# A change to a kernel

A Trainium2 kernel in raw Bass. Each change is traced through the code before it is run; then its result is given, and at the end why.

## The inputs

From the reference program:

~~~python
kernel_name = 'mk_perceiver_d1_seqx_r8_52d259'
~~~

The reference program's inputs, by name, type and shape:

~~~text
x: float32 [16, 32, 128]
ctx_1024: float32 [16, 512, 128]
mask_BxS2_bf1: bool [16, 512]
L0_xattn_ln1_s: float32 [128]
L0_xattn_ln1_b: float32 [128]
L0_xattn_lnc_s: float32 [128]
L0_xattn_lnc_b: float32 [128]
L0_xattn_Wq: float32 [128, 1024]
L0_xattn_Wkv: float32 [128, 2048]
L0_xattn_null_kv: float32 [2, 64]
L0_xattn_Wo: float32 [1024, 128]
L0_xattn_lno_s: float32 [128]
L0_xattn_lno_b: float32 [128]
L0_attn_w_qkv: float32 [128, 384]
L0_attn_b_qkv: float32 [384]
L0_attn_w_out: float32 [128, 128]
L0_attn_b_out: float32 [128]
L0_ffn_gate_w: float32 [128, 8]
L0_ffn_dense_1_w: float32 [8, 512, 128]
L0_ffn_dense_1_b: float32 [8, 512]
L0_ffn_dense_2_w: float32 [8, 128, 256]
L0_ffn_dense_2_b: float32 [8, 128]
~~~

## The kernel

This version passes the check below. Parts that the changes do not touch are left out, as marked.

~~~python
from contextlib import ExitStack
import concourse.bass as bass
from concourse import mybir
ALU = mybir.AluOpType
ACT = mybir.ActivationFunctionType
AX = mybir.AxisListType
F32 = mybir.dt.float32
I32 = mybir.dt.int32
BF16 = mybir.dt.bfloat16
U8 = mybir.dt.uint8
P = 128
B, N, C = 16, 32, 128
M = 512
H, D = 16, 64
GB = P // N
G = B // GB
T = M // P
HG = H // GB
KC = H * D // P
LD = C // 16
LR = 32 // LD
LJ = N + 1
PADS = 64 - N
E = 8
EB = 4
BODY_STEPS = 59
POOL_STEPS = 28
SCALE = H ** -0.5
BIG = 3e38
MAGIC = 0x5F3759DF
V_LN1S, V_LN1B, V_LNCS, V_LNCB, V_BQ, V_BK, V_BV, V_NK, V_NV = range(9)
V_B1 = 9
V_N = V_B1 + E * 4
K_ID, K_R, K_V, K_N = 0, P, P + LR, 2 * P + LR
K_IOTA = K_N
K_COLS = K_N + E
def at(t, i):
    return t[i] if isinstance(i, int) else t[bass.ds(i, 1)].squeeze(0)
def col(t, i):
    return t[:, i] if isinstance(i, int) else t[:, bass.ds(i, 1)].squeeze(1)
class Chain:
    def __init__(self, eng, sem):
        self.eng, self.sem, self.n, self.base = eng, sem, 0, 0
    def link(self, ins):
        ins.then_inc(self.sem, 1)
        self.n += 1
        self.eng.wait_ge(self.sem, self.base + self.n)
    def loop(self, it, per_body):
        self.start = self.n
        self.base = it * per_body
        self.per_body = per_body
    def end(self, times):
        assert self.n - self.start == self.per_body, (self.n - self.start, self.per_body)
        self.n += (times - 1) * self.per_body
        self.base = 0
def inv_sqrt(eng, link, tmp, out, var, eps, n, stt):
    v, a = (t[:, 0:n] for t in tmp)
    link(eng.tensor_scalar(v, var, eps, None, ALU.add))
    link(eng.tensor_scalar(out.bitcast(I32), v.bitcast(I32), -0.5, float(MAGIC), ALU.mult, ALU.add))
    for _ in range(3):
        link(eng.tensor_tensor(a, out, out, ALU.mult))
        if stt:
            link(eng.scalar_tensor_tensor(a, a, -0.5, v, ALU.mult, ALU.mult))
            link(eng.scalar_tensor_tensor(out, a, 1.5, out, ALU.add, ALU.mult))
        else:
            link(eng.tensor_tensor(a, a, v, ALU.mult))
            link(eng.tensor_scalar(a, a, -0.5, 1.5, ALU.mult, ALU.add))
            link(eng.tensor_tensor(out, out, a, ALU.mult))
def perceiver(nc, x, ctx_in, mask, vec, rows, const, wqT, wkT, wvT, wv, wo, wqkv, wout, gate, w1, w2, b2, out):
    with ExitStack() as ctx:
        def sb(name, shape, dt=F32):
            return ctx.enter_context(nc.sbuf_tensor(name, shape, dt))
        def ps(name, shape=(P, 512)):
            return ctx.enter_context(nc.psum_tensor(name, list(shape), F32))
        def sem(name):
            return ctx.enter_context(nc.semaphore(name))
        X = sb("X", [P, G, C])
        VEC = sb("VEC", [P, V_N])
        ROWS = sb("ROWS", [P, 3, C])
        CON = sb("CON", [P, K_COLS])
# ... lines 81 to 89 left out
        CTX = sb("CTX", [P, B, T, C])
        MK8 = sb("MK8", [P, B, M], U8)
        MB = sb("MB", [P, 2, M], BF16)
        A = sb("A", [P, H, C])
        Bm = sb("Bm", [P, H, C])
        U = sb("U", [P, P])
        NVW = sb("NVW", [P, C])
# ... lines 97 to 101 left out
        SNR = sb("SNR", [P, B, N])
        rowtmp = sb("rowtmp", [P, G, C])
        NC = sb("NC", [P, GB, T, C])
        cnT = sb("cnT", [P, 2, M])
        QK = sb("QK", [P, GB, H, N])
        SM = sb("SM", [P, GB, HG, M])
        PT = sb("PT", [P, T, M])
        AC = sb("AC", [P, H, P])
        PNR = sb("PNR", [P, GB, N])
        PNT = sb("PNT", [P, P])
        OUT1 = sb("OUT1", [P, C])
# ... lines 113 to 125 left out
        xrs = sb("xrs", [P, G])
        nt_v = sb("nt_v", [P, GB * T])
        nt_a = sb("nt_a", [P, GB * T])
        cn_v = sb("cn_v", [P, 2 * T])
        cn_a = sb("cn_a", [P, 2 * T])
        y1 = sb("y1", [P, C])
        xg = sb("xg", [P, C])
        xgT = sb("xgT", [P, P])
        XR = sb("XR", [P, GB, LR, N])
        qT = sb("qT", [P, P])
        kTe = sb("kTe", [P, GB, LJ])
        Kbd = sb("Kbd", [P, GB, LR, LJ])
        Vbd = sb("Vbd", [P, GB, C])
        SL = sb("SL", [P, 16, LJ])
        PL = sb("PL", [P, 16, N])
        PLT = sb("PLT", [P, 4, P])
        lmax = sb("lmax", [P, 16])
# ... lines 143 to 166 left out
        pA, pC = ps("pA"), ps("pC")
        pM = [ps("pM0"), ps("pM1")]
        ld_x, ld_vec, ld_con, ld_rows = sem("ld_x"), sem("ld_vec"), sem("ld_con"), sem("ld_rows")
        ld_wq, ld_wk, ld_wvT, ld_wv, ld_wo = sem("ld_wq"), sem("ld_wk"), sem("ld_wvT"), sem("ld_wv"), sem("ld_wo")
        ld_ctx = [sem(f"ld_ctx{g}") for g in range(G)]
        ld_mask = sem("ld_mask")
        ld_loc, ld_wl = sem("ld_loc"), sem("ld_wl")
        ld_e = [sem(f"ld_e{i}") for i in range(EB)]
        dve_step, act_step, pool_step, pe_step = sem("dve_step"), sem("act_step"), sem("pool_step"), sem("pe_step")
        moments_ready = sem("moments_ready")
        inv_ready = sem("inv_ready")
        mask_copied = sem("mask_copied")
        mask_ready = sem("mask_ready")
        wait_passed = {e.engine: sem(f"wait_passed_{n}") for n, e in
                       (("dve", nc.vector), ("pe", nc.tensor), ("pool", nc.gpsimd))}
        blk_zero = sem("blk_zero")
        x_normed, xT_ready, xT_copied = sem("x_normed"), sem("xT_ready"), sem("xT_copied")
# ... lines 184 to 192 left out
        probs_normed = sem("probs_normed")
        probsT_ready, pt_copied = sem("probsT_ready"), sem("pt_copied")
        pv_ready, ac_copied, pnT_ready = sem("pv_ready"), sem("ac_copied"), sem("pnT_ready")
        out_ready, out_copied = sem("out_ready"), sem("out_copied")
        l_xn, l_xT, l_xTc = sem("l_xn"), sem("l_xT"), sem("l_xTc")
        l_q, l_k, l_v = sem("l_q"), sem("l_k"), sem("l_v")
        l_qc, l_kc, l_vc = sem("l_qc"), sem("l_kc"), sem("l_vc")
        l_s, l_sub, l_exp, l_p, l_pT, l_pTc = (sem("l_s"), sem("l_sub"), sem("l_exp"), sem("l_p"), sem("l_pT"),
                                               sem("l_pTc"))
        l_s1 = sem("l_s1")
        l_o, l_oc, l_y, l_yc = sem("l_o"), sem("l_oc"), sem("l_y"), sem("l_yc")
        f_n, f_T, f_Tc, f_g, f_gd, f_ge, f_w, f_wT, f_wTc, f_b, f_bc = (
            sem(f"f_{n}") for n in ("n", "T", "Tc", "g", "gd", "ge", "w", "wT", "wTc", "b", "bc"))
        e_h, e_hc, e_sg, e_hT, e_y, e_yc = (sem(f"e_{n}") for n in ("h", "hc", "sg", "hT", "y", "yc"))
        x1_ready, x2_ready, st_out = sem("x1_ready"), sem("x2_ready"), sem("st_out")
        def passed(eng, i):
            if not isinstance(i, int):
                eng.sem_inc(wait_passed[eng.engine], 1)
# ... lines 211 to 213 left out
        def _(sp):
            sp.dma_start(X[:, :, :], x.rearrange("(g p) c -> p g c", p=P)).then_inc(ld_x, 16)
            sp.dma_start(VEC[:, :], vec).then_inc(ld_vec, 16)
            sp.dma_start(CON[:, :], const).then_inc(ld_con, 16)
            sp.dma_start(WqT[:, :, :], wqT.rearrange("(k p) c -> p k c", p=P)).then_inc(ld_wq, 16)
            sp.dma_start(WkT[:, :, :], wkT.rearrange("(k p) c -> p k c", p=P)).then_inc(ld_wk, 16)
            for g in range(G):
                sp.dma_start(CTX[:, GB * g:GB * (g + 1), :, :],
                             ctx_in[GB * g * M:GB * (g + 1) * M, :].rearrange("(b p t) c -> p b t c", p=P, t=T)
                             ).then_inc(ld_ctx[g], 16)
                if g == 0:
                    sp.dma_start(Wv[:, :], wv).then_inc(ld_wv, 16)
                    sp.dma_start(WvT[:, :, :], wvT.rearrange("(k p) c -> p k c", p=P)).then_inc(ld_wvT, 16)
                    sp.dma_start(Wo[:, :, :], wo.rearrange("(k p) c -> p k c", p=P)).then_inc(ld_wo, 16)
            sp.dma_start(ROWS[:, :, :], rows.broadcast_to([P, 3, C])).then_inc(ld_rows, 16)
            sp.dma_start(Wqkv[:, :], wqkv).then_inc(ld_loc, 16)
            sp.dma_start(Wout[:, :], wout).then_inc(ld_loc, 16)
            sp.dma_start(Gate[:, :], gate).then_inc(ld_loc, 16)
            sp.dma_start(B2[:, :], b2).then_inc(ld_loc, 16)
            for e in range(E):
                if e >= EB:
                    sp.wait_ge(e_y, e - EB + 1)
                sp.dma_start(W1s[e % EB][:, :, :, :], w1[e]).then_inc(ld_e[e % EB], 16)
                sp.dma_start(W2s[e % EB][:, :, :], w2[e]).then_inc(ld_e[e % EB], 16)
            sp.wait_ge(e_yc, E + 1)
            sp.dma_start(out.rearrange("(g p) c -> p g c", p=P), X[:, :, :]).then_inc(st_out, 16)
            sp.wait_ge(st_out, 16)
        @block.gpsimd
        def _(pool):
            pool.memset(NKblk[:, :], 0.0).then_inc(blk_zero, 1)
            pool.memset(NVblk[:, :], 0.0).then_inc(blk_zero, 1)
            pool.memset(PNR[:, :, :], 0.0).then_inc(blk_zero, 1)
            def mask_bias(b, k):
                pool.tensor_copy(MB[:, k, :], col(MK8, b)).then_inc(mask_copied, 1)
                pool.wait_ge(mask_copied, b + 1)
                passed(pool, b)
                pool.tensor_scalar(MB[:, k, :], MB[:, k, :], BIG, -BIG, ALU.mult, ALU.add).then_inc(mask_ready, 1)
            ch = Chain(pool, pool_step)
            def link(ins):
                ch.link(ins)
                passed(pool, ch.base)
            def ctx_inv(k, pairs):
                c = slice(k * T, (k + 2) * T)
                pool.wait_ge(moments_ready, pairs)
                passed(pool, pairs)
                inv_sqrt(pool, link, (cn_v, cn_a), crs[:, c], cmv[:, c, 1], 1e-6, 2 * T, False)
                pool.sem_inc(inv_ready, 1)
            pool.wait_ge(ld_mask, 16)
            mask_bias(0, 0)
            mask_bias(1, 1)
            ctx_inv(0, 1)
            ctx_inv(2, 2)
            def masks(b):
                for k in range(2):
                    pool.wait_ge(masked, (b + k - 1) * HG)
                    mask_bias(b + k, k)
            with pool.Fori(0, G - 1) as it:
                ch.loop(it, POOL_STEPS)
                for k in range(0, GB, 2):
                    masks(it * GB + k + 2)
                    ctx_inv(k, it * 2 + k // 2 + 3)
            ch.end(G - 1)
            masks((G - 1) * GB + 2)
        @block.scalar
        def _(act):
            act.dma_start(MK8[:, :, :].rearrange("p b m -> p (b m)"), mask.broadcast_to([P, B * M])).then_inc(ld_mask, 16)
            def copy_cT(b, k, first=False):
                act.wait_ge(cT_ready, b + 1)
                if not first:
                    act.wait_ge(scores_ready, b * HG - HG)
                act.activation(cnT[:, k % 2, :], pC[:, :], ACT.Identity, bias=VEC[:, V_LNCB:V_LNCB + 1],
                               scale=VEC[:, V_LNCS:V_LNCS + 1]).then_inc(cT_copied, 1)
            def copy_qk(g, first=False):
                for q in range(HG):
                    act.wait_ge(qk_ready, g * HG + q + 1)
                    if q == 0 and not first:
                        act.wait_ge(scores_ready, g * GB * HG)
                    act.copy(QK[:, :, GB * q:GB * (q + 1), :].rearrange("p k h i -> p h k i"),
                             pM[q % 2][:, :].rearrange("p (h k i) -> p h k i", h=GB, k=GB)).then_inc(qk_copied, 1)
            def exps(b, k):
                act.wait_ge(shift_ready, b + 1)
                act.activation(pn[:, k, :], snm[:, k, :], ACT.Exp).then_inc(exp_done, 1)
                for q in range(HG):
                    act.activation(SM[:, k, q, :], SM[:, k, q, :], ACT.Exp, bias=negm[:, k, q:q + 1],
                                   scale=SCALE, accum_out=rsum[:, k, q:q + 1]).then_inc(exp_done, 1)
            def copy_pT(b, tiles, first=False):
                for t in tiles:
                    act.wait_ge(probsT_ready, b * T + t + 1)
                    if t == 0 and not first:
                        act.wait_ge(pv_ready, b)
                    act.copy(PT[:, t, :], pP[t % 2][:, :]).then_inc(pt_copied, 1)
            def copy_ac(b, k, reads=None):
                act.wait_ge(pv_ready, b + 1)
                if reads is not None:
                    act.wait_ge(out_ready, reads)
                act.activation(AC[:, :, N * k:N * k + N], pA[:, :].rearrange("p (h i) -> p h i", h=H), ACT.Identity,
                               bias=VEC[:, V_LNCB:V_LNCB + 1], scale=VEC[:, V_LNCS:V_LNCS + 1]).then_inc(ac_copied, 1)
            def copy_out(g):
                act.wait_ge(out_ready, g + 1)
                act.copy(OUT1[:, :], pC[:, 0:C]).then_inc(out_copied, 1)
            def copy_xgT(g):
                act.wait_ge(l_xT, g + 1)
                act.copy(xgT[:, :], pC[:, 0:P])
                act.copy(XR[:, :, :, :], pC[:, 0:P].rearrange("p (b i) -> p b i", b=GB).unsqueeze(2)
                         .broadcast_to([P, GB, LR, N])).then_inc(l_xTc, 1)
            def local_exp(g):
                act.wait_ge(l_sub, g + 1)
                act.activation(SL[:, :, :], SL[:, :, :], ACT.Exp).then_inc(l_exp, 1)
            def copy_plT(g):
                act.wait_ge(l_pT, g + 1)
                act.copy(PLT[:, :, :].rearrange("p a b -> p (a b)"), pM[0][:, :]).then_inc(l_pTc, 1)
            def copy_heads(W, q, done):
                for e in range(2):
                    ins = act.copy(W[:, 4 * q + e:4 * q + 4:2, :],
                                   (pP, pS)[q % 2][e][:, 0:2 * C].rearrange("p (a c) -> p a c", a=2))
                ins.then_inc(done, 1)
# ... lines 330 to 334 left out
            act.wait_ge(sn_ready, 1)
            act.copy(sn_pad[:, :], pM[0][:, :]).then_inc(sn_copied, 1)
            copy_qk(0, True)
            for q in range(H // 4):
# ... lines 339 to 347 left out
            def body(it, first=False, last=False):
                for k in range(GB):
                    b = it * GB + k
                    if not (first and k == 0):
                        copy_ac(b - 1, (k - 1) % GB, it if k == 1 and not first else None)
                    if k == 2 and not first:
                        copy_xgT(it - 1)
                    if not (last and k == GB - 1):
                        exps(b + 1, (k + 1) % GB)
                    if k == 0 and not first:
                        copy_out(it - 1)
                    if k == 1 and not last:
                        copy_qk(it + 1)
                    copy_pT(b, (0, 1), first and k == 0)
                    if not (last and k > 0):
                        copy_cT(b + 3, k + 1)
                    if k == 3 and not first:
                        copy_plT(it - 1)
                    copy_pT(b, (2, 3))
                    if k == 2 and not first:
                        local_exp(it - 1)
            body(0, first=True)
            with act.Fori(1, G - 1) as it:
                body(it)
            body(G - 1, last=True)
            copy_ac(B - 1, GB - 1)
            for stage in (copy_out, copy_xgT, local_exp, copy_plT):
                stage(G - 1)
            act.wait_ge(f_T, 1)
            act.copy(fnT[:, :], pC[:, :]).then_inc(f_Tc, 1)
            act.wait_ge(f_gd, 1)
            act.activation(gp2[:, :], gd[:, :], ACT.Exp).then_inc(f_ge, 1)
            act.wait_ge(f_wT, 1)
            act.copy(gwT[:, :], pP[1][0:E, :]).then_inc(f_wTc, 1)
            with act.Fori(0, E) as e:
                for i in range(2):
                    act.wait_ge(e_hc, e * 2 + i + 3)
                    act.activation(hs[:, i, :], hg[:, i, :], ACT.Gelu_apprx_sigmoid).then_inc(e_sg, 1)
        @block.tensor
        def _(pe):
            def head_products(L, R, q, done):
                for a in range(2):
                    for e in range(2):
                        ins = pe.matmul((pP, pS)[q % 2][e][:, a * C:(a + 1) * C], L[64 * e:64 * e + 64, 2 * q + a, :],
                                        R[64 * e:64 * e + 64, 2 * q + a, :], start=True, stop=True)
                ins.then_inc(done, 1)
# ... lines 394 to 409 left out
            pe.wait_ge(u_copied, 1)
            pe.matmul(pM[0][:, :], U[:, :], xnT[:, :], start=True, stop=True).then_inc(sn_ready, 1)
            def qk(g, first=False):
                for q in range(HG):
                    if not (first and q < 2):
                        pe.wait_ge(qk_copied, g * HG + q - 1)
                    for h in range(4):
                        ins = pe.matmul(pM[q % 2][:, h * P:(h + 1) * P], A[:, 4 * q + h, :],
                                        xnT[:, bass.ds(g * P, P)], start=True, stop=True)
                    ins.then_inc(qk_ready, 1)
            def ctx_T(b, k, first=False):
                pe.wait_ge(ctx_normed, b + 1)
                if not first:
                    pe.wait_ge(cT_copied, b)
                for t in range(T):
                    ins = pe.transpose(pC[:, t * P:(t + 1) * P], NC[:, k, t, :], ident)
                ins.then_inc(cT_ready, 1)
            def scores(b, k, g, first=False):
                pe.wait_ge(cT_copied, b + 1)
                if k == 0:
                    pe.wait_ge(qk_copied, g * HG + HG)
                for q in range(HG):
                    if not (first and q < 2):
                        pe.wait_ge(masked, b * HG + q - 1)
                    pe.matmul(pS[q % 2][:, :], QK[:, k, 4 * q:4 * q + 4, :].rearrange("p h i -> p (h i)"),
                              cnT[:, k % 2, :], start=True, stop=True).then_inc(scores_ready, 1)
            def probs_T(b, k, t, first=False):
                if t == 0:
                    pe.wait_ge(probs_normed, b * HG + HG)
                if not (first and t < 2):
                    pe.wait_ge(pt_copied, b * T + t - 1)
                for q in range(HG):
                    ins = pe.transpose(pP[t % 2][:, q * P:(q + 1) * P], SM[:, k, q, t * P:(t + 1) * P], ident)
                ins.then_inc(probsT_ready, 1)
            def pv(b, k, t, first=False):
                if t == 0 and not first:
                    pe.wait_ge(ac_copied, b)
                pe.wait_ge(pt_copied, b * T + t + 1)
                ins = pe.matmul(pA[:, :], NC[:, k, t, :], PT[:, t, :], start=(t == 0), stop=(t == T - 1))
                if t == T - 1:
                    ins.then_inc(pv_ready, 1)
# ... lines 451 to 475 left out
            def project(g, contexts):
                pe.wait_ge(cT_copied, contexts)
                pe.wait_ge(pnT_ready, g + 1)
                pe.wait_ge(ac_copied, g * GB + GB)
                for h in range(H):
                    pe.matmul(pC[:, 0:C], AC[:, h, :], Bm[:, h, :], start=(h == 0), stop=False)
                pe.matmul(pC[:, 0:C], PNT[:, :], NVW[:, :], start=False, stop=True).then_inc(out_ready, 1)
            def local_T(g, contexts):
                pe.wait_ge(cT_copied, contexts)
                pe.wait_ge(l_xn, g + 1)
                pe.transpose(pC[:, 0:P], xg[:, :], ident).then_inc(l_xT, 1)
            def local_qkv(g):
                pe.wait_ge(l_xTc, g + 1)
                pe.matmul(pM[0][:, 0:P], Wqkv[:, 0:C], xgT[:, :], start=True, stop=True)
                pe.matmul(pM[0][:, P:2 * P], Wqkv[:, C:2 * C], xgT[:, :], start=True, stop=True).then_inc(l_k, 1)
                for b in range(GB):
                    ins = pe.matmul(pM[1][:, b * C:(b + 1) * C], XR[:, b, :, :].rearrange("p r i -> p (r i)"),
                                    Wqkv[:, 2 * C:3 * C], start=True, stop=True)
                ins.then_inc(l_v, 1)
            def local_scores(g):
                pe.wait_ge(l_kc, g + 1)
                pe.wait_ge(l_vc, g + 1)
                passed(pe, g)
                for half in range(2):
                    for b in range(GB):
                        for bank in range(2):
                            r = 2 * bank + half
                            ins = pe.matmul(pM[bank][N * b:N * b + N, half * LR * LJ:(half + 1) * LR * LJ],
                                            qT[32 * r:32 * r + 32, N * b:N * b + N],
                                            Kbd[32 * r:32 * r + 32, b, :, :].rearrange("p r j -> p (r j)"),
                                            start=True, stop=True)
                    ins.then_inc(l_s1, 1)
                    if half == 0:
                        pe.wait_ge(l_s1, g * 2 + 1)
                        passed(pe, g)
            def local_pT(g):
                pe.wait_ge(l_p, g + 1)
                for r in range(4):
                    ins = pe.transpose(pM[0][:, r * P:(r + 1) * P],
                                       PL[:, 4 * r:4 * r + 4, :].rearrange("p h j -> p (h j)"), ident)
                ins.then_inc(l_pT, 1)
            def local_pv(g):
                pe.wait_ge(l_pTc, g + 1)
                passed(pe, g)
                for b in range(GB):
                    for r in range(4):
                        ins = pe.matmul(pM[1][32 * r:32 * r + 32, N * b:N * b + N], Vbd[:, b, 32 * r:32 * r + 32],
                                        PLT[:, r, N * b:N * b + N], start=True, stop=True)
                ins.then_inc(l_o, 1)
            def local_out(g):
                pe.wait_ge(l_oc, g + 1)
                pe.matmul(pM[1][:, P:2 * P], oT[:, :], Wout[:, :], start=True, stop=True).then_inc(l_y, 1)
            def body(it, first=False, last=False):
                for k in range(GB):
                    b = it * GB + k
                    if not (last and k >= GB - 2):
                        scores(b + 2, (k + 2) % GB, it + (k + 2) // GB)
                    if k == 0 and not first:
                        project(it - 1, b + 3)
                    if k == 1 and not last:
                        qk(it + 1)
                    if k == 2 and not first:
                        local_qkv(it - 1)
                    probs_T(b, k, 0, first and k == 0)
                    probs_T(b, k, 1, first and k == 0)
                    if not (last and k > 0):
                        if k == 0 and not first:
                            pe.wait_ge(out_copied, it)
                        if k == 2 and not first:
                            pe.wait_ge(l_xTc, it)
                        ctx_T(b + 3, (k + 3) % GB)
                    if k == 3 and not first:
                        local_pT(it - 1)
                    probs_T(b, k, 2)
                    pv(b, k, 0, first and k == 0)
                    probs_T(b, k, 3)
                    if k == 3 and not first:
                        local_pv(it - 1)
                    pv(b, k, 1)
                    pv(b, k, 2)
                    if k == 2 and not first:
                        local_scores(it - 1)
                    if k == 3 and not first:
                        local_out(it - 1)
                    pv(b, k, 3)
                    if k == 1 and not first:
                        local_T(it - 1, B if last else b + 4)
            pe.wait_ge(ld_loc, 64)
            body(0, first=True)
            with pe.Fori(1, G - 1) as it:
                body(it)
            body(G - 1, last=True)
            project(G - 1, B)
# ... lines 569 to 588 left out
            def hidden(e, s, loads):
                pe.wait_ge(ld_e[s], loads)
                for i in range(2):
                    pe.wait_ge(e_hc, e * 2 + i + 1)
                    for v in range(2):
                        ins = pe.matmul((pS, pP)[i][v][:, :], W1s[s][:, v, i, :], fnT[:, :], start=True, stop=True)
                    ins.then_inc(e_h, 1)
            def down(e, s):
                pe.wait_ge(e_hT, e * 2 + 2)
                pe.wait_ge(e_yc, e + 1)
                for g in range(G):
                    for i in range(2):
                        ins = pe.matmul(pA[:, g * C:(g + 1) * C], hT[:, i, g * P:(g + 1) * P], W2s[s][:, i, :],
                                        start=(i == 0), stop=(i == 1))
                ins.then_inc(e_y, 1)
# ... lines 604 to 610 left out
        def _(dve):
            ch = Chain(dve, dve_step)
            link = ch.link
            def norm_rows(dst, src, eps, n):
                passed(dve, ch.base)
                for g in range(n):
                    ins = dve.bn_stats(xstat[:, g, :], src(g))
                link(ins)
                passed(dve, ch.base)
                for g in range(n):
                    ins = dve.bn_aggr(xmv[:, g, :], xstat[:, g, :])
                link(ins)
                inv_sqrt(dve, link, (nt_v, nt_a), xrs[:, 0:n], xmv[:, 0:n, 1], eps, n, True)
                for g in range(n):
                    ins = dve.tensor_scalar(dst(g), src(g), xmv[:, g, 0:1], xrs[:, g:g + 1], ALU.subtract, ALU.mult)
                return ins
            def place(blk, src, done):
                for e in range(2):
                    for kp in range(2):
                        start = kp * 192 + 32 * e
                        ins = dve.tensor_copy(blk[64 * e:64 * e + 64, start:start + 3 * 257 + 1:257], src(e, kp))
                ins.then_inc(done, 1)
# ... lines 633 to 636 left out
            link(norm_rows(lambda g: rowtmp[:, g, :], lambda g: X[:, g, :], 1e-5, G))
            norm_rows(lambda g: rowtmp[:, g, :], lambda g: rowtmp[:, g, :], 1e-6, G).then_inc(x_normed, 1)
            def ctx_stats(g, k):
                passed(dve, g)
                for t in range(T):
                    src = CTX[:, GB * g + k, t, :] if isinstance(g, int) else col(CTX, g * GB + k)[:, t, :]
                    ins = dve.bn_stats(cstat[:, k * T + t, :], src)
                return ins
            def ctx_moments(g, k):
                ctx_stats(g, k)
                link(ctx_stats(g, k + 1))
                passed(dve, ch.base)
                for i in range(k * T, (k + 2) * T):
                    ins = dve.bn_aggr(cmv[:, i, :], cstat[:, i, :])
                ins.then_inc(moments_ready, 1)
            def ctx_apply(g, k):
                for t in range(T):
                    src = CTX[:, GB * g + k, t, :] if isinstance(g, int) else col(CTX, g * GB + k)[:, t, :]
                    n = k * T + t
                    ins = dve.tensor_scalar(NC[:, k, t, :], src, cmv[:, n, 0:1], crs[:, n:n + 1], ALU.subtract, ALU.mult)
                ins.then_inc(ctx_normed, 1)
            dve.wait_ge(xT_ready, 1)
            dve.tensor_scalar(xnT[:, :], pM[1][:, :], VEC[:, V_LN1S:V_LN1S + 1], VEC[:, V_LN1B:V_LN1B + 1],
                              ALU.mult, ALU.add).then_inc(xT_copied, 1)
            dve.wait_ge(vb_ready, 1)
            link(dve.tensor_scalar(nvk[:, :], pA[:, 0:KC], -1.0, VEC[:, V_NV:V_NV + 1], ALU.mult, ALU.add))
# ... lines 663 to 671 left out
            link(dve.transpose(SNR[:, :, :].rearrange("p b g -> p (b g)"), sn_pad[:, :]))
            def mask_max(b, k):
                dve.wait_ge(mask_ready, b + 1)
                for q in range(HG):
                    dve.wait_ge(scores_ready, b * HG + q + 1)
                    passed(dve, b)
                    ins = dve.tensor_tensor_reduce(SM[:, k, q, :], pS[q % 2][:, :], MB[:, k % 2, :], 1.0, -BIG,
                                                   ALU.add, ALU.max, mrow[:, k, q:q + 1])
                    ins.then_inc(masked, 1)
                dve.wait_ge(masked, b * HG + HG)
                null = col(SNR, b)[:, 0:HG]
                link(dve.tensor_tensor(mx4[:, :], mrow[:, k, :], null, ALU.max))
                link(dve.tensor_scalar(negm[:, k, :], mx4[:, :], -SCALE, None, ALU.mult))
                dve.scalar_tensor_tensor(snm[:, k, :], null, SCALE, negm[:, k, :], ALU.mult,
                                         ALU.add).then_inc(shift_ready, 1)
            def sums(b, k):
                dve.wait_ge(exp_done, (b + 1) * (HG + 1))
                link(dve.tensor_tensor(lsum[:, :], rsum[:, k, :], pn[:, k, :], ALU.add))
                link(dve.reciprocal(rinv[:, k, :], lsum[:, :]))
                for q in range(HG):
                    dve.tensor_scalar(SM[:, k, q, :], SM[:, k, q, :], rinv[:, k, q:q + 1], None,
                                      ALU.mult).then_inc(probs_normed, 1)
                link(dve.tensor_tensor(PNR[:, k, 0:HG], pn[:, k, :], rinv[:, k, :], ALU.mult))
            def local_norm1(g):
                xr = col(X, g)
                dve.wait_ge(out_copied, g + 1)
                link(norm_rows(lambda _: y1[:, :], lambda _: OUT1[:, :], 1e-6, 1))
                link(dve.tensor_tensor(y1[:, :], y1[:, :], ROWS[:, 0, :], ALU.mult))
                link(dve.tensor_tensor(y1[:, :], y1[:, :], ROWS[:, 1, :], ALU.add))
                link(dve.tensor_tensor(xr, xr, y1[:, :], ALU.add))
            def local_norm2(g):
                xr = col(X, g)
                norm_rows(lambda _: xg[:, :], lambda _: xr, 1e-5, 1).then_inc(l_xn, 1)
            def local_qkv(g):
                dve.wait_ge(l_k, g + 1)
                dve.tensor_scalar(qT[:, :], pM[0][:, 0:P], VEC[:, V_BQ:V_BQ + 1], LD ** -0.5, ALU.add, ALU.mult)
                link(dve.tensor_scalar(kTe[:, :, 0:N], pM[0][:, P:2 * P].rearrange("p (b i) -> p b i", b=GB),
                                       VEC[:, V_BK:V_BK + 1], None, ALU.add))
                for r in range(LR):
                    ins = dve.tensor_scalar(Kbd[:, :, r, :], kTe[:, :, :], CON[:, K_R + r:K_R + r + 1], None, ALU.mult)
                ins.then_inc(l_kc, 1)
                dve.wait_ge(l_v, g + 1)
                dve.tensor_tensor(Vbd[:, :, :], pM[1][:, :].rearrange("p (b c) -> p b c", b=GB),
                                  CON[:, K_V:K_V + C].unsqueeze(1).broadcast_to([P, GB, C]), ALU.mult).then_inc(l_vc, 1)
            def local_max(g):
                dve.wait_ge(l_s1, g * 2 + 2)
                views = [pM[i][:, 0:2 * LR * LJ].rearrange("p (h j) -> p h j", j=LJ) for i in range(2)]
                for i in range(2):
                    ins = dve.tensor_reduce(lmax[:, 8 * i:8 * i + 8], views[i], AX.X, ALU.max)
                link(ins)
                for i in range(2):
                    ins = dve.tensor_tensor(SL[:, 8 * i:8 * i + 8, :], views[i],
                                            lmax[:, 8 * i:8 * i + 8].unsqueeze(2).broadcast_to([P, 8, LJ]),
                                            ALU.subtract)
                ins.then_inc(l_sub, 1)
            def local_probs(g):
                dve.wait_ge(l_exp, g + 1)
                link(dve.tensor_scalar(SL[:, :, N:LJ], SL[:, :, N:LJ], float(PADS), None, ALU.mult))
                link(dve.tensor_reduce(lden[:, :], SL[:, :, :], AX.X, ALU.add))
                link(dve.reciprocal(lrec[:, :], lden[:, :]))
                dve.tensor_tensor(PL[:, :, :], SL[:, :, 0:N], lrec[:, :].unsqueeze(2).broadcast_to([P, 16, N]),
                                  ALU.mult).then_inc(l_p, 1)
            def local_o(g):
                dve.wait_ge(l_o, g + 1)
                dve.tensor_scalar(oT[:, :], pM[1][:, 0:P], VEC[:, V_BV:V_BV + 1], None, ALU.add).then_inc(l_oc, 1)
            def local_add(g):
                xr = col(X, g)
                dve.wait_ge(l_y, g + 1)
                link(dve.tensor_tensor(xr, xr, pM[1][:, P:2 * P], ALU.add))
                link(dve.tensor_tensor(xr, xr, ROWS[:, 2, :], ALU.add))
            mask_max(0, 0)
            mask_max(1, 1)
            sums(0, 0)
            for g in range(1, G):
                dve.wait_ge(ld_ctx[g], 16)
            dve.wait_ge(ld_rows, 16)
            for b in range(GB):
                ins = dve.tensor_copy(kTe[:, b, N:LJ], VEC[:, V_BK:V_BK + 1])
            link(ins)
            def body(it, first=False, last=False):
                for k in range(GB):
                    b = it * GB + k
                    if not (last and k > 0):
                        if not (first and k == 0):
                            dve.wait_ge(pv_ready, b)
                        if k % 2:
                            dve.wait_ge(inv_ready, it * 2 + k // 2 + 3)
                            passed(dve, b)
                        ctx_apply(it + (k + 3) // GB, (k + 3) % GB)
                    if not (last and k >= GB - 2):
                        mask_max(b + 2, (k + 2) % GB)
                    if k == 3 and not first:
                        local_probs(it - 1)
                    if k == GB - 1:
                        if not first:
                            dve.wait_ge(out_ready, it)
                        dve.transpose(PNT[:, :], PNR[:, :, :].rearrange("p k g -> p (k g)")).then_inc(pnT_ready, 1)
                        dve.wait_ge(pnT_ready, it + 1)
                    if not (last and k == GB - 1):
                        sums(b + 1, (k + 1) % GB)
                    if k == 1 and not first:
                        local_norm2(it - 1)
                    if not last and k < 2:
                        ctx_moments(it + 1, 2 * k)
                    if k == 0 and not first:
                        local_norm1(it - 1)
                    if k == 2 and not first:
                        local_qkv(it - 1)
                        local_max(it - 1)
                    if k == 3 and not first:
                        local_o(it - 1)
                        local_add(it - 1)
            body(0, first=True)
            with dve.Fori(1, G - 1) as it:
                ch.loop(it - 1, BODY_STEPS)
                body(it)
            ch.end(G - 2)
            body(G - 1, last=True)
            for stage in (local_norm1, local_norm2, local_qkv, local_max, local_probs, local_o, local_add):
                stage(G - 1)
            norm_rows(lambda g: fn[:, g, :], lambda g: X[:, g, :], 1e-5, G).then_inc(f_n, 1)
            dve.tensor_scalar(b1v[:, :, :], VEC[:, V_B1:V_B1 + 4 * E].rearrange("p (e v i) -> p e v i", v=2, i=2)[:, :, 1, :],
                              1.0, None, ALU.add)
            dve.wait_ge(f_g, 1)
            link(dve.tensor_copy(gt[:, :, :].rearrange("p g e -> p (g e)"), pP[0][:, 0:G * E]))
            def bc(t):
                return t[:, :].unsqueeze(2).broadcast_to([P, G, E])
            def first_best(src, m, one_hot):
                link(dve.tensor_reduce(m[:, :], src[:, :, :], AX.X, ALU.max))
                link(dve.tensor_tensor(g_a[:, :, :], src[:, :, :], bc(m), ALU.is_equal))
                link(dve.tensor_tensor(g_a[:, :, :], g_a[:, :, :],
                                       CON[:, K_IOTA:K_IOTA + E].unsqueeze(1).broadcast_to([P, G, E]), ALU.mult))
                link(dve.tensor_reduce(gi[:, :], g_a[:, :, :], AX.X, ALU.max))
                link(dve.tensor_tensor(one_hot[:, :, :], g_a[:, :, :], bc(gi), ALU.is_equal))
            first_best(gt, gm1, g_is1)
            link(dve.scalar_tensor_tensor(g_rest[:, :, :], g_is1[:, :, :], -BIG, gt[:, :, :], ALU.mult, ALU.add))
            first_best(g_rest, gm2, g_is2)
            dve.tensor_tensor(gd[:, :], gm2[:, :], gm1[:, :], ALU.subtract).then_inc(f_gd, 1)
            dve.wait_ge(f_ge, 1)
            link(dve.tensor_scalar(gp1[:, :], gp2[:, :], 1.0, None, ALU.add))
# ... lines 812 to 818 left out
            dve.tensor_tensor(X[:, :, :].rearrange("p g c -> p (g c)"), X[:, :, :].rearrange("p g c -> p (g c)"),
                              pA[:, :], ALU.add).then_inc(e_yc, 1)
            def clip(e):
                for i in range(2):
                    dve.wait_ge(e_h, e * 2 + i + 1)
                    bias = VEC[:, bass.ds(e * 4 + V_B1 + i, 1)]
                    dve.tensor_scalar(hg[:, i, :], (pS, pP)[i][0][:, :], bias, 9.0, ALU.add, ALU.min)
                    dve.tensor_scalar(hv[:, i, :], (pS, pP)[i][1][:, :], col(b1v, e)[:, i:i + 1], -8.0, ALU.add,
                                      ALU.max).then_inc(e_hc, 1)
            def swiglu(e, first=False):
                for i in range(2):
                    dve.wait_ge(e_sg, e * 2 + i + 1)
                    if i == 0 and not first:
                        dve.wait_ge(e_y, e)
                    dve.scalar_tensor_tensor(hT[:, i, :], hv[:, i, :], 10.0, hs[:, i, :], ALU.min,
                                             ALU.mult).then_inc(e_hT, 1)
            def add_expert(e):
                dve.wait_ge(e_y, e + 1)
                dve.wait_ge(e_yc, e + 1)
                for g in range(G):
                    ins = dve.scalar_tensor_tensor(X[:, g, :], pA[:, g * C:(g + 1) * C], gw[:, g, bass.ds(e, 1)],
                                                   X[:, g, :], ALU.mult, ALU.add)
                ins.then_inc(e_yc, 1)
# ... lines 842 to 852 left out
def kernel(**inputs):
# ... lines 854 to 860 left out
    b1 = a["L0_ffn_dense_1_b"].reshape(E, 2, P, 2).transpose(2, 0, 3, 1).reshape(P, 4 * E)
    vec = np.concatenate([np.stack([a["L0_xattn_ln1_s"], a["L0_xattn_ln1_b"], a["L0_xattn_lnc_s"], a["L0_xattn_lnc_b"],
                                    bqkv[0], bqkv[1], bqkv[2], np.concatenate([nk, nk]), np.concatenate([nv, nv])],
                                   axis=1), b1], axis=1)
    rows = np.stack([a["L0_xattn_lno_s"], a["L0_xattn_lno_b"], a["L0_attn_b_out"]])[None]
    ch = np.arange(P)
    const = np.zeros((P, K_COLS), np.float32)
    const[:, K_ID:K_ID + P] = np.eye(P)
    const[:, K_R:K_R + LR] = (ch[:, None] // LD) % LR == np.arange(LR)[None]
    const[:, K_V:K_V + C] = ch[:, None] // N == (ch[None] // LD) % LR
    const[:, K_IOTA:K_IOTA + E] = E - np.arange(E)
    w1 = a["L0_ffn_dense_1_w"].reshape(E, 2, P, 2, C).transpose(0, 4, 3, 1, 2)
    w2 = a["L0_ffn_dense_2_w"].reshape(E, C, 2, P).transpose(0, 3, 2, 1)
    mask = a["mask_BxS2_bf1"].view(np.uint8).reshape(B, P, T).transpose(0, 2, 1).reshape(1, B * M)
    arrays = {
        "x": a["x"].reshape(B * N, C), "ctx_in": a["ctx_1024"].reshape(B * M, C), "mask": mask, "vec": vec,
        "rows": rows, "const": const, "wqT": wq.T, "wkT": wkv[:, :H * D].T, "wvT": wkv[:, H * D:].T,
        "wv": wkv[:, H * D:], "wo": wo, "wqkv": a["L0_attn_w_qkv"], "wout": a["L0_attn_w_out"],
        "gate": a["L0_ffn_gate_w"], "w1": w1, "w2": w2, "b2": a["L0_ffn_dense_2_b"],
# ... lines 880 to 882 left out
    aps = [nc.dram_tensor(n, v.shape, mybir.dt.from_np(v.dtype), kind="ExternalInput").ap() for n, v in arrays.items()]
    out = nc.dram_tensor("out_dram", (B * N, C), F32, kind="ExternalOutput").ap()
# ... lines 885 to 888 left out
~~~

## The check

Each version is built for the chip and then run in the instruction-level simulator with its race detector on. The run must end, and the outputs must be finite and agree with the reference within bounds. A version can fail by a data race, a semaphore race, a deadlock, NaN or inf, wrong values, a read of memory that it has not written, or a refusal by the build. The simulator fills memory that was never written with NaN and refuses most reads of bytes that still belong to an earlier tile.

## Change 1, to the kernel above

~~~diff
--- before.py
+++ after.py
@@ -23,17 +23,16 @@
 PADS = 64 - N
 E = 8
 EB = 4
-BODY_STEPS = 59
-POOL_STEPS = 28
+BODY_STEPS = 42
+POOL_STEPS = 45
 SCALE = H ** -0.5
 BIG = 3e38
 MAGIC = 0x5F3759DF
 V_LN1S, V_LN1B, V_LNCS, V_LNCB, V_BQ, V_BK, V_BV, V_NK, V_NV = range(9)
 V_B1 = 9
 V_N = V_B1 + E * 4
-K_ID, K_R, K_V, K_N = 0, P, P + LR, 2 * P + LR
-K_IOTA = K_N
-K_COLS = K_N + E
+K_ID, K_R, K_V, K_IOTA = 0, P, P + LR, P + 2 * LR
+K_COLS = K_IOTA + E
 def at(t, i):
     return t[i] if isinstance(i, int) else t[bass.ds(i, 1)].squeeze(0)
 def col(t, i):
@@ -129,11 +128,14 @@
         cn_v = sb("cn_v", [P, 2 * T])
         cn_a = sb("cn_a", [P, 2 * T])
         y1 = sb("y1", [P, C])
+        ostat = sb("ostat", [P, 6])
+        omv = sb("omv", [P, 2])
+        ors = sb("ors", [P, 1])
         xg = sb("xg", [P, C])
         xgT = sb("xgT", [P, P])
         XR = sb("XR", [P, GB, LR, N])
         qT = sb("qT", [P, P])
-        kTe = sb("kTe", [P, GB, LJ])
+        kbias = sb("kbias", [P, LR])
         Kbd = sb("Kbd", [P, GB, LR, LJ])
         Vbd = sb("Vbd", [P, GB, C])
         SL = sb("SL", [P, 16, LJ])
@@ -174,6 +176,7 @@
         ld_e = [sem(f"ld_e{i}") for i in range(EB)]
         dve_step, act_step, pool_step, pe_step = sem("dve_step"), sem("act_step"), sem("pool_step"), sem("pe_step")
         moments_ready = sem("moments_ready")
+        out_moments = sem("out_moments")
         inv_ready = sem("inv_ready")
         mask_copied = sem("mask_copied")
         mask_ready = sem("mask_ready")
@@ -197,6 +200,7 @@
         l_xn, l_xT, l_xTc = sem("l_xn"), sem("l_xT"), sem("l_xTc")
         l_q, l_k, l_v = sem("l_q"), sem("l_k"), sem("l_v")
         l_qc, l_kc, l_vc = sem("l_qc"), sem("l_kc"), sem("l_vc")
+        pad_ready = sem("pad_ready")
         l_s, l_sub, l_exp, l_p, l_pT, l_pTc = (sem("l_s"), sem("l_sub"), sem("l_exp"), sem("l_p"), sem("l_pT"),
                                                sem("l_pTc"))
         l_s1 = sem("l_s1")
@@ -258,6 +262,15 @@
                 passed(pool, pairs)
                 inv_sqrt(pool, link, (cn_v, cn_a), crs[:, c], cmv[:, c, 1], 1e-6, 2 * T, False)
                 pool.sem_inc(inv_ready, 1)
+            def out_norm(g):
+                xr = col(X, g)
+                pool.wait_ge(out_moments, g + 1)
+                passed(pool, g)
+                inv_sqrt(pool, link, (cn_v, cn_a), ors[:, :], omv[:, 1:2], 1e-6, 1, False)
+                link(pool.tensor_scalar(y1[:, :], OUT1[:, :], omv[:, 0:1], ors[:, :], ALU.subtract, ALU.mult))
+                link(pool.tensor_tensor(y1[:, :], y1[:, :], ROWS[:, 0, :], ALU.mult))
+                link(pool.tensor_tensor(y1[:, :], y1[:, :], ROWS[:, 1, :], ALU.add))
+                pool.tensor_tensor(xr, xr, y1[:, :], ALU.add).then_inc(x1_ready, 1)
             pool.wait_ge(ld_mask, 16)
             mask_bias(0, 0)
             mask_bias(1, 1)
@@ -267,13 +280,22 @@
                 for k in range(2):
                     pool.wait_ge(masked, (b + k - 1) * HG)
                     mask_bias(b + k, k)
-            with pool.Fori(0, G - 1) as it:
-                ch.loop(it, POOL_STEPS)
-                for k in range(0, GB, 2):
-                    masks(it * GB + k + 2)
-                    ctx_inv(k, it * 2 + k // 2 + 3)
-            ch.end(G - 1)
+            def body(it, first=False):
+                masks(it * GB + 2)
+                ctx_inv(0, it * 2 + 3)
+                if not first:
+                    out_norm(it - 1)
+                masks(it * GB + 4)
+                ctx_inv(2, it * 2 + 4)
+            body(0, first=True)
+            pool.wait_ge(ld_rows, 16)
+            with pool.Fori(1, G - 1) as it:
+                ch.loop(it - 1, POOL_STEPS)
+                body(it)
+            ch.end(G - 2)
             masks((G - 1) * GB + 2)
+            out_norm(G - 2)
+            out_norm(G - 1)
         @block.scalar
         def _(act):
             act.dma_start(MK8[:, :, :].rearrange("p b m -> p (b m)"), mask.broadcast_to([P, B * M])).then_inc(ld_mask, 16)
@@ -316,6 +338,19 @@
                 act.copy(xgT[:, :], pC[:, 0:P])
                 act.copy(XR[:, :, :, :], pC[:, 0:P].rearrange("p (b i) -> p b i", b=GB).unsqueeze(2)
                          .broadcast_to([P, GB, LR, N])).then_inc(l_xTc, 1)
+            def local_k(g):
+                act.wait_ge(l_k, g + 1)
+                for r in range(LR):
+                    ins = act.activation(Kbd[:, :, r, 0:N], pM[0][:, P:2 * P].rearrange("p (b i) -> p b i", b=GB),
+                                         ACT.Identity, bias=kbias[:, r:r + 1], scale=CON[:, K_R + r:K_R + r + 1])
+                ins.then_inc(l_kc, 1)
+            def local_v(g):
+                act.wait_ge(l_v, g + 1)
+                for r in range(LR):
+                    ins = act.activation(Vbd[:, :, :].rearrange("p b (a r d) -> p b a r d", r=LR, d=LD)[:, :, :, r, :],
+                                         pM[1][:, :].rearrange("p (b a r d) -> p b a r d", b=GB, r=LR, d=LD)[:, :, :, r, :],
+                                         ACT.Copy, scale=CON[:, K_V + r:K_V + r + 1])
+                ins.then_inc(l_vc, 1)
             def local_exp(g):
                 act.wait_ge(l_sub, g + 1)
                 act.activation(SL[:, :, :], SL[:, :, :], ACT.Exp).then_inc(l_exp, 1)
@@ -359,19 +394,24 @@
                     if k == 1 and not last:
                         copy_qk(it + 1)
                     copy_pT(b, (0, 1), first and k == 0)
+                    if k == 2 and not first:
+                        local_k(it - 1)
                     if not (last and k > 0):
                         copy_cT(b + 3, k + 1)
+                    copy_pT(b, (2,))
                     if k == 3 and not first:
                         copy_plT(it - 1)
-                    copy_pT(b, (2, 3))
+                    copy_pT(b, (3,))
                     if k == 2 and not first:
+                        local_v(it - 1)
                         local_exp(it - 1)
+            act.wait_ge(pad_ready, 1)
             body(0, first=True)
             with act.Fori(1, G - 1) as it:
                 body(it)
             body(G - 1, last=True)
             copy_ac(B - 1, GB - 1)
-            for stage in (copy_out, copy_xgT, local_exp, copy_plT):
+            for stage in (copy_out, copy_xgT, local_k, local_v, local_exp, copy_plT):
                 stage(G - 1)
             act.wait_ge(f_T, 1)
             act.copy(fnT[:, :], pC[:, :]).then_inc(f_Tc, 1)
@@ -493,8 +533,8 @@
                                     Wqkv[:, 2 * C:3 * C], start=True, stop=True)
                 ins.then_inc(l_v, 1)
             def local_scores(g):
+                pe.wait_ge(l_qc, g + 1)
                 pe.wait_ge(l_kc, g + 1)
-                pe.wait_ge(l_vc, g + 1)
                 passed(pe, g)
                 for half in range(2):
                     for b in range(GB):
@@ -516,6 +556,7 @@
                 ins.then_inc(l_pT, 1)
             def local_pv(g):
                 pe.wait_ge(l_pTc, g + 1)
+                pe.wait_ge(l_vc, g + 1)
                 passed(pe, g)
                 for b in range(GB):
                     for r in range(4):
@@ -544,17 +585,17 @@
                         if k == 2 and not first:
                             pe.wait_ge(l_xTc, it)
                         ctx_T(b + 3, (k + 3) % GB)
+                    probs_T(b, k, 2)
+                    pv(b, k, 0, first and k == 0)
                     if k == 3 and not first:
                         local_pT(it - 1)
-                    probs_T(b, k, 2)
-                    pv(b, k, 0, first and k == 0)
                     probs_T(b, k, 3)
+                    pv(b, k, 1)
+                    if k == 2 and not first:
+                        local_scores(it - 1)
                     if k == 3 and not first:
                         local_pv(it - 1)
-                    pv(b, k, 1)
                     pv(b, k, 2)
-                    if k == 2 and not first:
-                        local_scores(it - 1)
                     if k == 3 and not first:
                         local_out(it - 1)
                     pv(b, k, 3)
@@ -693,26 +734,19 @@
                                       ALU.mult).then_inc(probs_normed, 1)
                 link(dve.tensor_tensor(PNR[:, k, 0:HG], pn[:, k, :], rinv[:, k, :], ALU.mult))
             def local_norm1(g):
-                xr = col(X, g)
                 dve.wait_ge(out_copied, g + 1)
-                link(norm_rows(lambda _: y1[:, :], lambda _: OUT1[:, :], 1e-6, 1))
-                link(dve.tensor_tensor(y1[:, :], y1[:, :], ROWS[:, 0, :], ALU.mult))
-                link(dve.tensor_tensor(y1[:, :], y1[:, :], ROWS[:, 1, :], ALU.add))
-                link(dve.tensor_tensor(xr, xr, y1[:, :], ALU.add))
+                passed(dve, g)
+                link(dve.bn_stats(ostat[:, :], OUT1[:, :]))
+                passed(dve, g)
+                dve.bn_aggr(omv[:, :], ostat[:, :]).then_inc(out_moments, 1)
             def local_norm2(g):
                 xr = col(X, g)
+                dve.wait_ge(x1_ready, g + 1)
                 norm_rows(lambda _: xg[:, :], lambda _: xr, 1e-5, 1).then_inc(l_xn, 1)
-            def local_qkv(g):
+            def local_q(g):
                 dve.wait_ge(l_k, g + 1)
-                dve.tensor_scalar(qT[:, :], pM[0][:, 0:P], VEC[:, V_BQ:V_BQ + 1], LD ** -0.5, ALU.add, ALU.mult)
-                link(dve.tensor_scalar(kTe[:, :, 0:N], pM[0][:, P:2 * P].rearrange("p (b i) -> p b i", b=GB),
-                                       VEC[:, V_BK:V_BK + 1], None, ALU.add))
-                for r in range(LR):
-                    ins = dve.tensor_scalar(Kbd[:, :, r, :], kTe[:, :, :], CON[:, K_R + r:K_R + r + 1], None, ALU.mult)
-                ins.then_inc(l_kc, 1)
-                dve.wait_ge(l_v, g + 1)
-                dve.tensor_tensor(Vbd[:, :, :], pM[1][:, :].rearrange("p (b c) -> p b c", b=GB),
-                                  CON[:, K_V:K_V + C].unsqueeze(1).broadcast_to([P, GB, C]), ALU.mult).then_inc(l_vc, 1)
+                dve.tensor_scalar(qT[:, :], pM[0][:, 0:P], VEC[:, V_BQ:V_BQ + 1], LD ** -0.5, ALU.add,
+                                  ALU.mult).then_inc(l_qc, 1)
             def local_max(g):
                 dve.wait_ge(l_s1, g * 2 + 2)
                 views = [pM[i][:, 0:2 * LR * LJ].rearrange("p (h j) -> p h j", j=LJ) for i in range(2)]
@@ -745,12 +779,15 @@
             for g in range(1, G):
                 dve.wait_ge(ld_ctx[g], 16)
             dve.wait_ge(ld_rows, 16)
+            link(dve.tensor_scalar(kbias[:, :], CON[:, K_R:K_R + LR], VEC[:, V_BK:V_BK + 1], None, ALU.mult))
             for b in range(GB):
-                ins = dve.tensor_copy(kTe[:, b, N:LJ], VEC[:, V_BK:V_BK + 1])
-            link(ins)
+                ins = dve.tensor_copy(Kbd[:, b, :, N], kbias[:, :])
+            ins.then_inc(pad_ready, 1)
             def body(it, first=False, last=False):
                 for k in range(GB):
                     b = it * GB + k
+                    if k == 1 and not last:
+                        mask_max(b + 2, (k + 2) % GB)
                     if not (last and k > 0):
                         if not (first and k == 0):
                             dve.wait_ge(pv_ready, b)
@@ -758,8 +795,10 @@
                             dve.wait_ge(inv_ready, it * 2 + k // 2 + 3)
                             passed(dve, b)
                         ctx_apply(it + (k + 3) // GB, (k + 3) % GB)
-                    if not (last and k >= GB - 2):
+                    if not (k == 1 and not last or last and k >= GB - 2):
                         mask_max(b + 2, (k + 2) % GB)
+                    if k == 2 and not first:
+                        local_q(it - 1)
                     if k == 3 and not first:
                         local_probs(it - 1)
                     if k == GB - 1:
@@ -776,7 +815,6 @@
                     if k == 0 and not first:
                         local_norm1(it - 1)
                     if k == 2 and not first:
-                        local_qkv(it - 1)
                         local_max(it - 1)
                     if k == 3 and not first:
                         local_o(it - 1)
@@ -787,7 +825,7 @@
                 body(it)
             ch.end(G - 2)
             body(G - 1, last=True)
-            for stage in (local_norm1, local_norm2, local_qkv, local_max, local_probs, local_o, local_add):
+            for stage in (local_norm1, local_norm2, local_q, local_max, local_probs, local_o, local_add):
                 stage(G - 1)
             norm_rows(lambda g: fn[:, g, :], lambda g: X[:, g, :], 1e-5, G).then_inc(f_n, 1)
             dve.tensor_scalar(b1v[:, :, :], VEC[:, V_B1:V_B1 + 4 * E].rearrange("p (e v i) -> p e v i", v=2, i=2)[:, :, 1, :],
@@ -867,7 +905,7 @@
     const = np.zeros((P, K_COLS), np.float32)
     const[:, K_ID:K_ID + P] = np.eye(P)
     const[:, K_R:K_R + LR] = (ch[:, None] // LD) % LR == np.arange(LR)[None]
-    const[:, K_V:K_V + C] = ch[:, None] // N == (ch[None] // LD) % LR
+    const[:, K_V:K_V + LR] = ch[:, None] // N == np.arange(LR)[None]
     const[:, K_IOTA:K_IOTA + E] = E - np.arange(E)
     w1 = a["L0_ffn_dense_1_w"].reshape(E, 2, P, 2, C).transpose(0, 4, 3, 1, 2)
     w2 = a["L0_ffn_dense_2_w"].reshape(E, C, 2, P).transpose(0, 3, 2, 1)
~~~

### Trace

1. The diff in order.
 - Constants: `BODY_STEPS` 42, `POOL_STEPS` 45; `K_V` narrows to `LR` columns, `K_IOTA` moves to `P + 2 * LR`.
 - Buffers: `ostat`, `omv`, `ors`, `kbias` added; `kTe` removed. Semaphores: `out_moments`, `pad_ready` added.
 - GpSimd: `out_norm` added (reads `OUT1`, `omv`, `ROWS`; writes `ors`, `y1`, `X`; bumps `x1_ready`); the loop is peeled to body(0), `Fori(1, G - 1)`, tail.
 - ScalarE: `local_k` (`pM[0]` to `Kbd`, `l_kc`), `local_v` (`pM[1]` to `Vbd`, `l_vc`); `copy_pT` split; `pad_ready` wait.
 - TensorE: `local_scores` waits `l_qc`, `l_kc` and no longer `l_vc`; `local_pv` gains `l_vc`; `local_pT`, `local_scores`, `local_pv` move.
 - VectorE: `local_norm1` cut to moments; `local_norm2` waits `x1_ready`; `local_qkv` becomes `local_q`; `mask_max` moves ahead at k=1; pads go into `Kbd`.
 - Host: `const[:, K_V:K_V + LR]`.

2. Do the step constants match? VectorE per body: `mask_max` 2×4=8, `sums` 3×4=12, `ctx_moments` 2, `local_norm1` 1, `local_norm2` 2+11=13, `local_max` 1, `local_probs` 3, `local_add` 2. The sum is 42. GpSimd: each `ctx_inv` is 2+3×4=14 links, two give 28; `out_norm` adds 14+3=17, giving 45. `ch.loop(it - 1, ...)` with `ch.end(G - 2)` fits two trips, it=1 and 2. Both asserts hold.

3. Constants layout: identity 0:128, `K_R` 128:132, `K_V` 132:136, `K_IOTA` 136:144. The old mask `ch // N == (col // LD) % LR` becomes a per-partition scale for r, which is the same mask. `Kbd` gets K_R·k + K_R·bk, equal to the old (k + bk)·K_R; the pad column N is `kbias`. The values agree.

4. Is the pad column ready before its first reader? `kbias` is linked, then `tensor_copy(Kbd[:, b, :, N], kbias[:, :])` carries `pad_ready`; ScalarE does `act.wait_ge(pad_ready, 1)` before body 0, and TensorE reads `Kbd` only after ScalarE's `l_kc`. Columns 0:N are written by `local_k`. Every byte has a writer.

5. Can `OUT1` be overwritten while GpSimd reads it? `copy_out(g+1)` needs `out_ready` g+2, from `project(g+1)`, which needs `pnT_ready` g+2. VectorE issues that transpose after `dve.wait_ge(x1_ready, g + 1)`, which follows GpSimd's linked read of `OUT1`. `omv`, `ostat`, `y1` and X column g ride on the same out_moments/x1_ready handshake: `local_norm1(g+1)` comes after `local_norm2(g)`. `ROWS` is guarded by `pool.wait_ge(ld_rows, 16)`. These are ordered.

6. Does GpSimd's new order lock against VectorE? Take it=1. GpSimd: masks 6 and 7 (needing `masked` for contexts 4 and 5, finished in body 0), `ctx_inv(0, 5)`, `out_norm(0)` (needs `out_moments` 1), masks 8 and 9, `ctx_inv(2, 6)`. VectorE k=0: `mask_max(6)`, `ctx_moments(2, 0)` raising `moments_ready` to 5, `local_norm1(0)` raising `out_moments` to 1. k=1: `mask_max(7)`, wait `inv_ready` 5, `ctx_apply`, `local_norm2(0)` waiting `x1_ready` 1, `ctx_moments(2, 2)`. k=2: `mask_max(8)`, whose mask needs contexts 6 and 7 masked at most. No cycle appears. In the tail, masks 14 and 15 come first, then `out_norm(2)` and `out_norm(3)`.

7. Does the early `mask_max(b + 2, 3)` at k=1 overwrite a live `SM` slot? At it=1 it writes slot 3 for context 7; slot 3's former context is 3. The k=0 wait `dve.wait_ge(pv_ready, b)` with b=4 means pv of contexts 0 to 3 is complete, and those follow all `probs_T(3)` reads. The scores for 7 need `ctx_apply(1, 3)`, done at k=0. This place is sound.

8. Who reads `pM[0]` after `l_k`? VectorE `local_q` reads columns 0:P and ScalarE `local_k` reads P:2P, both gated only by `l_k` g+1. Are they ordered against each other? No wait joins them; `l_qc` and `l_kc` both go to TensorE. The Trainium skill's PSUM page counts a ScalarE read with a VectorE read of one bank and quadrant as a collision, disjoint columns included. Whether the detector reports read against read is not settled by the printed code; the hazard stands as possible.

9. Who reads `pM[1]` after `l_v`, and who writes it next? TensorE `local_qkv` fills `pM[1][:, b * C:(b + 1) * C]` for b=0..3, all 512 columns, and raises `l_v`. The reader is now ScalarE:
 `pM[1][:, :].rearrange(...)[:, :, :, r, :]` for r=0..3, with `l_vc` on the last.
 The next writer is `local_scores`: `pM[bank][N * b:N * b + N, half * LR * LJ:(half + 1) * LR * LJ]`, with bank=1 included. LR·LJ=132, so columns 0:264 of `pM[1]` are rewritten over all four 32-row groups.

10. Is that write ordered after the read? Its waits are `l_qc` g+1 (VectorE's read of `pM[0]`) and `l_kc` g+1 (ScalarE's read of `pM[0]`). The removed `l_vc` wait was the one covering `pM[1]`; it now stands in `local_pv`, which runs at k=3.
 Trip it=1, k=2, b=6, g=0. ScalarE order: `copy_pT(6, (0, 1))`, `local_k(0)` raising `l_kc` to 1, `copy_cT(9)`, `copy_pT(6, (2,))`, `copy_pT(6, (3,))`, then `local_v(0)`.
 TensorE order: `probs_T(6, 2)`, `pv(6, 0)`, `probs_T(6, 3)`, `pv(6, 1)`, `local_scores(0)`, `pv(6, 2)`, `pv(6, 3)`.

11. Could another wait order it indirectly? `pv(6, 1)` waits `pt_copied` 6·4+2=26, which is `copy_pT` tile 1, before `local_v`. `probs_T(6, 3)` also waits `pt_copied` 26 (6·4+3−1). The `passed(pe, g)` calls only bump a counter as far as printed. Even `pt_copied` 28 would precede `local_v` on ScalarE's queue. VectorE's `l_qc` depends on `l_k` and on earlier waits in its queue, none of which needs `local_v(0)`. So nothing before `local_scores(0)` implies that `local_v(0)` has run; ScalarE still has `copy_cT` and two `copy_pT` to do, so the write will often land first.
 TensorE write against ScalarE read of one bank is unordered: a data race, with V replaced by scores in columns 0:264 when the write wins.

12. Could it stall before reaching that point? TensorE at k=2 needs `l_xTc` 1 (ScalarE `copy_xgT` early at k=2), then `l_kc` and `l_qc`, each issued without depending on `local_scores`. Body 1 gets there. Later, `local_max` waits `l_s1`, and `local_exp` follows `local_v`; no cycle.

13. Remaining operands: Identity with `[P,1]` bias and scale matches existing use; `ACT.Copy` with a pointer scale is new, but ACTIVATE takes pointer scales. GpSimd touches only SBUF in `out_norm`. The left-out lines could mention `kTe` or `K_N`; they are not judged.

14. Weighing: the unordered `pM[1]` overwrite by `local_scores` against `local_v` exists on every trip from it=1 and in the printed lines nothing closes it. The `pM[0]` double read is a second, weaker case of the same class. Wrong values would follow from the overwrite, but the race detector should meet it first. The forecast is a failure by data race.

Verdict before the run: it fails with a data race (chance of passing: 4 in 100).

### Result

The version failed with a data race.

~~~text
PsumBankConflict: PSUM bank conflict (core 0): Activation READ(pM0) and the earlier DVE READ(pM0) both use PSUM bank 6, partitions 0-31, and nothing orders them: the earlier instruction is DVE instruction #364 and engine Activation is only synchronized with DVE instructions through #356.
Prior Instruction I-3060 : DVE TensorScalarPtr wait:S[l_k]>=R[DVE_DVE___fori_2618_i_snap_2621] out=[dt.float32@qT_set:[[128, 128], [1, 128]]] in=[dt.float32@pM0_set:[[512, 128], [1, 128]], dt.float32@VEC_set+4:[[41, 128], [1, 1]], 0.3535533905932738] op0=AluOpType.add reverse0=False op1=AluOpType.mult reverse1=False apply_transpose=False is_tensor_scalar_addr=False is_scalar_tensor_tensor=False is_tensor_tensor_scan=False negate_second_output=False  update:S[l_qc]++1
Current Instruction I-912 : ACT Activation wait:S[l_k]>=R[Activation_Activation___fori_778_i_snap_781] out=[dt.float32@Kbd_set:[[528, 128], [132, 4], [1, 32]]] in=[dt.float32@pM0_set+128:[[512, 128], [1, 128]], dt.float32@kbias_set:[[4, 128], [1, 1]], dt.float32@CON_set+128:[[144, 128], [1, 1]], 0] func=ActivationFunctionType.Identity 
~~~

## Trying a fix

Step 8 names this pair: DVE instruction #364 is `local_q`, and the Activation read of `pM0`, synchronized only through #356, is `local_k`. ScalarE must wait for `l_qc`. The same slip on `pM[1]`, steps 9 to 11, needs `l_vc` before `local_scores`.

~~~diff
--- before.py
+++ after.py
@@ -341,4 +341,5 @@
             def local_k(g):
                 act.wait_ge(l_k, g + 1)
+                act.wait_ge(l_qc, g + 1)
                 for r in range(LR):
                     ins = act.activation(Kbd[:, :, r, 0:N], pM[0][:, P:2 * P].rearrange("p (b i) -> p b i", b=GB),
@@ -536,4 +537,5 @@
                 pe.wait_ge(l_qc, g + 1)
                 pe.wait_ge(l_kc, g + 1)
+                pe.wait_ge(l_vc, g + 1)
                 passed(pe, g)
                 for half in range(2):
~~~

`l_qc` puts the VectorE read before `local_k`; `l_vc` puts `local_v` before both score banks are written. The main risk is a cycle. `local_q` needs only earlier ScalarE work, and `probs_T(b, k, 3)` precedes `local_scores`, so ScalarE can finish `copy_pT(b, (3,))` and reach `local_v`. Step counts and space stay the same. A hidden fault in the GpSimd handshake or an omitted tail remains possible, but a pass is likely. Chance of passing: 86 in 100.

The patched version passed the check.

The pass confirms that both waits together satisfy the check without a deadlock; this version was not run on a chip. No run had the `l_qc` wait without the `l_vc` wait in `local_scores`, so the need for the second rests on the printed lines. The patch cures the fault and gives up two overlaps: `local_q` with `local_k`, and `local_v` with `local_scores`. It leaves ScalarE's `l_k` wait and the `l_vc` wait in `local_pv` redundant, so both could be removed.

## Why change 1 failed

The deciding rule is in the PSUM page of the Trainium skill: two engines may not use one bank and 32-partition quadrant at once, reads and disjoint columns included. Before the change, both reads of `pM[0]` stood in VectorE's `local_qkv`, in one engine's queue. The `pM[1]` read stood there too, and the `l_vc` wait in `local_scores` put it before the overwrite.

A chip could be harmed too, where the two reads overlap in time: that page measured overlapping streams of ScalarE reads and VectorE reads of one bank and quadrant raising the collision error on 20 of 20 executes, and says that colliding readers mostly get wrong data. This kernel on a chip: not run.

The trace in hindsight. Step 8 found the reported pair, but step 14 put the fault of steps 9 to 11 first. Step 14 is false in "a second, weaker case": the PSUM page measures read against read as an error on 20 of 20 executes, and the check stops on it. Step 8 left open "Whether the detector reports read against read"; the result settles that it does. The `pM[1]` overwrite of steps 9 to 11 is unordered in the printed lines, but no run reported it: `local_scores` waits `l_kc`, so the reported reads come first. The patched version orders it with `l_vc`. The recounted numbers 42, 45, 132, 264 and 26 hold.

To carry over. When a change splits the readers of one PSUM bank and 32-partition quadrant between VectorE and ScalarE, look for an order from one read to the other, by one wait or a chain of them, even for disjoint columns; a shared producer semaphore gives none.
